# A change to a kernel

A Trainium2 kernel in raw Bass. Each change is traced through the code before it is run; then its result is given, and at the end why.

## The inputs

From the reference program:

~~~python
kernel_name = 'mk_macaron_d1_jaxref_r8_3e8491'
~~~

The reference program's inputs, by name, type and shape:

~~~text
L0_attn_x: float32 [8, 256, 256]
L0_attn_wq_idx: float32 [256, 2048]
L0_attn_wk_idx: float32 [256, 128]
L0_attn_w_iw: float32 [256, 16]
L0_attn_wq: float32 [256, 2048]
L0_attn_wk: float32 [256, 128]
L0_attn_wv: float32 [256, 128]
L0_attn_wo: float32 [2048, 256]
L0_ffn_gate_w: float32 [256, 8]
L0_ffn_w_gate: float32 [8, 256, 176]
L0_ffn_w_up: float32 [8, 256, 176]
L0_ffn_w_down: float32 [8, 176, 256]
L0_ffn_sw_gate: float32 [256, 352]
L0_ffn_sw_up: float32 [256, 352]
L0_ffn_sw_down: float32 [352, 256]
~~~

## The kernel

This version passes the check below. Parts that the changes do not touch are left out, as marked.

~~~python
import numpy as np
import concourse.bass as bass
import concourse.mybir as mybir
from collections import Counter
# ... lines 5 to 10 stand in the diff
NE = 8
HE = 176
NT = 39
BLOCK = 2432
PLACES = ([4608 + BLOCK * e for e in range(8)], [0, 2432, 4864, 8192, 10624, 13056, 16384, 18816])
ROOM = 2176
SPARE = NE * ROOM
BATCHES = (((0, 1), (2, 3)), ((0, 1), (2,), (3,)))
NEG = -1e30
MARK = -3e38
SCALE = float(128) ** -0.5
# ... lines 22 to 28 stand in the diff
        return [("split", q, eh, el) for q in names]
    def norm(key, g, at, eng):
# ... lines 31 to 45 stand in the diff
            if s < len(tasks):
# ... lines 47 to 55 left out
    def sparse(n, fills):
        yield ("turn_x", n, 0)
        yield ("turn_x", n, 1)
        for j in range(NT + 2):
            if j + 4 < NT:
                yield ("fetch", n, j + 4)
            if j < NT:
                yield ("hidden", n, j)
            if 0 <= j - 1 < NT:
                yield ("turn_g", n, j - 1)
            if j >= 2:
                yield ("sink", n, j - 2)
            if j + 2 < NT:
                yield ("turn_x", n, j + 2)
            yield from fills(j)
    def prefetch(n):
        return [("fetch", n, j) for j in range(4)]
# ... lines 73 to 98 stand in the diff
            yield from split("act", "dve", parts[15])
        if (s, late) == (9, 1):
# ... lines 101 to 108 stand in the diff
            if i and i <= len(names):
                yield from split("pool", "pool", names[i - 1])
            if i < len(names):
                yield from bring(names[i])
    yield from sparse(0, fill2)
# ... lines 114 to 140 stand in the diff
            yield ("rough", "a", 4, 8, 4)
# ... lines 142 to 158 left out
    left = []
    def begin_topk(g):
        left.extend((what, g, b, r) for b in range(2) for what, r in [("best", r) for r in range(4)] + [("mask", 0)])
# ... lines 162 to 191 left out
    def prepare(U):
        at = lambda g: [(p, "m1", 4 * g, 4, 4 * g) for p in ("stats", "rough", "moments")]
        if U in (33, 34, 35):
# ... lines 195 to 199 left out
        elif U in (44, 45, 46):
# ... lines 201 to 207 left out
        elif U == 49:
            yield ("logits", 1, 1, 0)
# ... lines 210 to 220 stand in the diff
                yield ("centre", "m1", 2, 8, "act")
            elif U == 60:
                yield ("flip", "m1", 2, 1, 2)
# ... lines 224 to 232 stand in the diff
        idx = gi < NG
        if 0 < u < 14 and idx:
# ... lines 235 to 285 left out
        if U in (34, 36, 38):
# ... lines 287 to 296 left out
    def fill4(s, late):
# ... lines 298 to 302 left out
        if (s, late) == (0, 0):
            yield from norm("m1", 3, 12, "dve")
# ... lines 305 to 328 stand in the diff
    return {"m0": (0, 1, 2, 3), "a": (0, 1, 1, 1), "q": (0, 0, 0, 1), "m1": (4, 5, 0, 1)}[key][g]
# ... lines 330 to 335 left out
    kind = st[0]
# ... lines 337 to 347 left out
    if kind in ("turn_x", "hidden", "turn_g", "sink"):
        return ({"turn_x": 0, "hidden": 2, "turn_g": 4, "sink": 6}[kind] + st[2] % 2,)
    if kind in ("project", "q"):
# ... lines 351 to 353 left out
    if kind in ("l", "scores"):
# ... lines 355 to 357 left out
    if kind in ("values", "flip_p"):
# ... lines 359 to 362 left out
def tally(stages):
    n, at, whole = Counter(), {}, {}
    left = {}
    for st in stages:
        at[st] = dict(n)
        kind = st[0]
        n[kind] += 1
        for b in banks(st):
            n["bank", b] += 1
        if kind == "split":
            n["hi", st[2]] += 1
            n["lo", st[3]] += 1
        if kind == "flip":
            n["flipped", buffer(st[1], st[2])] = 2 * n["flip"]
# ... lines 377 to 395 stand in the diff
    def wait_ge(self, sem, value):
        if value > self.had.get(sem.name, 0):
            self.e.wait_ge(sem, value)
            self.had[sem.name] = value
def macaron_kernel(nc, x, cst_in, row_in, gw_in, wsh_in, wex_in, wqi_in, ws_in, wiw_in, wq_in, wo_in, out):
# ... lines 401 to 404 left out
    u32 = mybir.dt.uint32
    ALU = mybir.AluOpType
# ... lines 407 to 413 stand in the diff
            return stack.enter_context(nc.sbuf_tensor(name, shape, dt))
        def dram(name, shape, dt=f32):
            return nc.dram_tensor(name, shape, dt, kind="Internal").ap()
        def carve(arena, o, shape):
            v = arena[:, o:o + int(np.prod(shape))]
            if len(shape) == 2:
                v = v.rearrange("p (a b) -> p a b", b=shape[1])
            elif len(shape) == 3:
                v = v.rearrange("p (a b c) -> p a b c", b=shape[1], c=shape[2])
            return v
        def f(ap):
# ... lines 425 to 436 stand in the diff
        onesb = sb("onesb", [128, 128], bf16)
        upperb = sb("upperb", [128, 128], bf16)
# ... lines 439 to 445 stand in the diff
        W2 = sb("W2", [128, 2, 16])
        gws = sb("gws", [128, 2, 2 * NE], f32r)
        wiws = sb("wiws", [128, 2, 2 * NH], f32r)
        PA = sb("PA", [128, 2816])
        st6 = sb("st", [128, 16, 6])
# ... lines 451 to 461 stand in the diff
                            ("ST2", (NE,)), ("OC", (2,)), ("MM", (NE, NE)), ("gw", (2, NE)), ("wiw", (2, NH)),
                            ("upper", (128,)), ("ROW", (120,))):
# ... lines 464 to 466 left out
        (LG, O1, O2, EX, MS, T1, T2, m1, m2, k1, m1x, ts8, NTI, NTF, BE, IB, DE, ST2, OC, MM, gw, wiw, upper,
# ... lines 468 to 487 stand in the diff
            W = [PA[:, 2048:2816], A("W", [128, 768])]
# ... lines 489 to 491 left out
            QIH = R1[:, 18944:19200].rearrange("p (b n) -> p b n", b=2)
            QIL = R1[:, 19200:19456].rearrange("p (b n) -> p b n", b=2)
            QH = R1[:, 19456:20480].rearrange("p (r b n) -> p r b n", r=4, b=2)
            QL = R1[:, 20480:21504].rearrange("p (r b n) -> p r b n", r=4, b=2)
            QF = A("QF", [128, 4, 2, 128])
            KF = A("KF", [128, 2, 128])
            KH, KL = A("KH", [128, GT], f32r), A("KL", [128, GT], f32r)
            VH, VL = A("VH", [128, 4, 128], f32r), A("VL", [128, 4, 128], f32r)
            M8 = A("M8", [128, 4, 8])
            NB, SM, RC = (A(q, [128, 2, 4]) for q in ("NB", "SM", "RC"))
            KIH, KIL = A("KIH", [128, GT], f32r), A("KIL", [128, GT], f32r)
            R = A("R", [128, 2, 384])
            IW = A("IW", [128, 4, NH])
# ... lines 505 to 527 stand in the diff
            what, k = name[0], name[-1]
# ... lines 529 to 541 left out
            src, arena = {"wq": (wq_in, R1), "wo": (wo_in, R1[:, 8192:16384])}[what]
# ... lines 543 to 545 left out
        for st in stages:
# ... lines 547 to 551 left out
                held[k] = st[1]
# ... lines 553 to 566 stand in the diff
            return S[f"full{landed[name][0]}"], 16 * landed[name][1]
# ... lines 568 to 570 left out
        LAST = [[st for st in stages if st[0] == "count" and st[1] == m][-1] for m in range(2)]
# ... lines 572 to 577 stand in the diff
            if c < 0:
                return S["bank2"], 0
            return drained(GU[c], 2 + c % 2)
        def x_split(key, g):
            return [drained(FLIP[key, g], b) for b in FLIP[key, g][3:5]]
# ... lines 583 to 850 left out
        def _(e):
# ... lines 852 to 854 left out
            for st in stages:
# ... lines 856 to 867 left out
                elif kind == "centre" and a[3] == "act":
# ... lines 869 to 873 left out
                    elif key == "q":
                        t.wait_ge(S["lo_pool"], n[("lo", "pool")])
                    elif (key, g) == ("m1", 1):
                        t.wait_ge(S["bias"], 16)
                        t.wait_ge(S["acc"], 256)
# ... lines 879 to 885 stand in the diff
                    name = a[0]
                    _, w, dst = weight(name)
                    t.wait_ge(*arrived(name))
                    if name[0] in ("wqi", "sm"):
                        t.wait_ge(S["sink"], NT)
# ... lines 891 to 900 stand in the diff
                    t.wait_ge(S["gu"], 2 * c + 1)
                    t.wait_ge(*tm_done(c - 2))
                    t.wait_ge(S["sink"], n.get("sink", 0))
                    e.activation(MOE[m].SM[:, s % 2, :], PS[s % 2][:, :], ACT.Silu).then_inc(S[f"bank{s % 2}"], 1)
# ... lines 905 to 1014 left out
        def _(e):
            t = Lane(e)
            own = [0]
            wrote = {}
            def then(ins):
                own[0] += 1
                ins.then_inc(S["dve"], 1)
                return own[0]
            def after(value):
                t.wait_ge(S["dve"], value)
            def tt(o, p, q, alu):
                return e.tensor_tensor(o, p, q, alu)
            def ts(o, i, p, q, o1, o2=ALU.bypass):
                return e.tensor_scalar(o, i, p, q, o1, o2) if q is not None else e.tensor_scalar(o, i, p, None, o1)
            for st in stages:
                kind, a, n = st[0], st[1:], at[st]
# ... lines 1031 to 1042 stand in the diff
                    t.wait_ge(S["ghi"], 2)
                    tt(wiws[:, :, NH:2 * NH], wiw, f(wiws[:, :, 0:NH]), ALU.subtract).then_inc(S["gates"], 1)
                elif kind == "stats":
                    key, first_, num, o = a
# ... lines 1047 to 1056 left out
                elif kind in ("rough", "moments"):
                    key, first_, num, o = a
# ... lines 1059 to 1077 left out
                        e.scalar_tensor_tensor(vn, mv[:, q, 0], -1.0, vy, ALU.mult, ALU.mult).then_inc(S["rstd"], 1)
                elif kind == "centre" and a[3] == "dve":
                    key, g, o, _ = a
                    t.wait_ge(S["rstd"], n["moments"])
                    t.wait_ge(S["xt"], n.get(("flipped", buffer(key, g)), 0))
                    if key == "a":
                        t.wait_ge(S["sct1"], 128)
# ... lines 1085 to 1091 stand in the diff
                    name = a[0]
                    _, w, dst = weight(name)
                    t.wait_ge(S["hi_" + a[1]], n.get(("hi", a[1]), 0) + 1)
                    tt(dst[:, w:2 * w], room(name, w), f(dst[:, 0:w]),
                       ALU.subtract).then_inc(S["lo_dve"], 1)
                elif kind == "flip":
                    key, g = a[0:2]
                    H, L = SLOTS[slot(key, g)]
                    for dc, bank in enumerate(a[2:4]):
                        t.wait_ge(S["xh"], 2 * n.get("flip", 0) + 1 + dc)
                        tt(L[:, dc, :], PS[bank][:, :], f(H[:, dc, :]), ALU.subtract).then_inc(S[f"bank{bank}"], 1)
                elif kind == "logits":
                    m, g, bank = a
                    t.wait_ge(S["gate"], n.get("logits", 0) + 1)
# ... lines 1106 to 1112 stand in the diff
                    after(c)
                    tt(LG[:, 4 * g:4 * g + 4, :], LG[:, 4 * g:4 * g + 4, :], two[:, :, 1, :], ALU.add).then_inc(
                        S[f"bank{bank}"], 1)
                elif kind in ("pick", "sel"):
                    m, q = a
                    groups = BATCHES[m][q]
                    o, num = 4 * groups[0], 4 * len(groups)
                    r = slice(o, o + num)
                    across = lambda v: v[:, r].rearrange("p (t o) -> p t o", o=1).to_broadcast([128, num, NE])
# ... lines 1122 to 1182 left out
                    e.tensor_copy(XI[:, 1, r], k1[:, r]).then_inc(S["xi"], 1)
# ... lines 1184 to 1209 left out
                elif kind == "offs":
                    m, bank = a
                    t.wait_ge(S["offp"], m + 1)
                    if m:
                        t.wait_ge(S["hid"], NT)
# ... lines 1215 to 1259 stand in the diff
                    bank = 2 + s % 2
# ... lines 1261 to 1272 left out
                elif kind == "down" and a[2] == 2:
                    m, g, i = a
                    t.wait_ge(S["down"], n.get("down", 0) + 1)
                    for b in range(2):
                        xs = X[:, 4 * g + 2 * b:4 * g + 2 * b + 2, :]
                        y = PS[4 + b][:, :].rearrange("p (t d) -> p t d", d=D)
                        t.wait_ge(S["xres"], max(wrote.get(4 * g + 2 * b, 0), wrote.get(4 * g + 2 * b + 1, 0)))
                        e.scalar_tensor_tensor(xs, y, 0.5, xs, ALU.mult, ALU.add).then_inc(S["xres"], 1)
# ... lines 1281 to 1287 left out
                elif kind == "hidden":
# ... lines 1289 to 1291 left out
                    t.wait_ge(S["sil"], c + 1)
# ... lines 1293 to 1300 stand in the diff
                    t.wait_ge(S["gth"], NT * m + j + 1)
                    tt(MOE[m].GTL[0:88, j % 2, :], PS[bank][0:88, 0:256], f(MOE[m].GTH[0:88, j % 2, :]),
                       ALU.subtract).then_inc(S[f"bank{bank}"], 1)
                elif kind == "sink" and a[1] % 2 == 1:
                    m, j = a
# ... lines 1306 to 1321 stand in the diff
                    for k in range(4):
                        t.wait_ge(S[f"yst{k}"], 16 * len(range(k, NT, 4)))
                elif kind == "second":
                    t.wait_ge(S["y"], 64)
                elif kind == "project":
                    which, g = a
                    c = n.get("project", 0)
                    XH, XL = ((KIH, KIL), (KH, KL))[which]
                    t.wait_ge(S["kh"], c + 1)
                    tt(XL[:, :], PS[0][:, :], f(XH[:, :]), ALU.subtract).then_inc(S["bank0"], 1)
                elif kind == "values":
                    c = n.get("values", 0)
                    for z in range(2):
                        src = PS[3 + z][:, :].rearrange("p (t l n) -> p t l n", t=2, l=2)
# ... lines 1336 to 1437 left out
                elif kind == "wo" and a[0] % 16 >= 14:
# ... lines 1439 to 1441 left out
                    xs = X[:, 4 * g + 2 * b:4 * g + 2 * b + 2, :]
# ... lines 1443 to 1446 left out
        def _(e):
            t = Lane(e)
            own = [0]
            def then(ins):
# ... lines 1451 to 1459 stand in the diff
                    m = a[0]
                    if m == 0:
# ... lines 1462 to 1474 stand in the diff
                    name, eh, el = a
                    _, w, dst = weight(name)
                    if eh == "pool":
# ... lines 1478 to 1486 left out
                        e.tensor_copy(dst[:, 0:w], room(name, w)).then_inc(S["hi_pool"], 1)
                    if el == "pool":
# ... lines 1489 to 1514 stand in the diff
                    t.wait_ge(S["y"], 64)
# ... lines 1516 to 1535 left out
        def _(e):
# ... lines 1537 to 1546 left out
            for st in stages:
# ... lines 1548 to 1555 left out
                elif kind == "bring":
                    src, w, _ = weight(a[0])
# ... lines 1558 to 1563 left out
                elif kind == "zfill":
                    m = a[0]
                    t.wait_ge(S["blank"], m + 1)
                    c = LAST[m]
# ... lines 1568 to 1575 stand in the diff
                        t.wait_ge(S[f"sct{g}"], 128 * (m + 1))
                    t.wait_ge(S["zf"], 144 * (m + 1))
# ... lines 1578 to 1596 stand in the diff
            for g in range(NG):
                t.wait_ge(S[f"out{g}"], 16)
def kernel(**inputs):
# ... lines 1600 to 1609 left out
    down = _np.concatenate([a["ffn_sw_down"], _np.zeros((32, D), a["ffn_sw_down"].dtype)], axis=0).reshape(3, 128, D)
# ... lines 1611 to 1619 left out
    row = _np.concatenate([less.reshape(64), ROOM * _np.arange(NE), NE - _np.arange(NE), _np.diff(PLACES[0]), [0],
                           _np.diff(PLACES[1]), [0], _np.zeros(24)])
# ... lines 1622 to 1627 stand in the diff
        "row_in": row.astype(_np.float32),
# ... lines 1629 to 1647 left out
~~~

## The check

Each version is built for the chip and then run in the instruction-level simulator with its race detector on. The run must end, and the outputs must be finite and agree with the reference within bounds. A version can fail by a data race, a semaphore race, a deadlock, NaN or inf, wrong values, a read of memory that it has not written, or a refusal by the build. The simulator fills memory that was never written with NaN and refuses most reads of bytes that still belong to an earlier tile.

## Change 1, to the kernel above

~~~diff
--- before.py
+++ after.py
@@ -5,6 +5,7 @@
 from contextlib import ExitStack
 T = 2048
 D = 256
+DW = D + 2
 NG = 4
 GT = 512
 NH = 16
@@ -22,7 +23,6 @@
 EPS = 1e-5
 TILES = [(b, h, 384 * b + 128 * h, 128 * (h + 1)) for b in range(2) for h in range(2)]
 def order():
-    pend = []
     def bring(*names):
         return [("bring", q) for q in names]
     def split(eh, el, *names):
@@ -31,15 +31,9 @@
         return [(p, key, 4 * g, 4, at) for p in ("stats", "rough", "moments")] + [("centre", key, g, at, eng)]
     def part(n, q):
         return ("ex", n, q // 2, q % 2)
-    def collect(n, *tiles):
-        pend.extend(tiles)
-        return [("collect", n, i) for i in tiles]
-    def add(n, k):
-        out = [("add", n, i) for i in pend[:k]]
-        del pend[:k]
-        return out
     def scatters(n, *groups):
-        return [("scatter", n, i) for g in groups for i in range(4 * g, 4 * g + 4)]
+        return [st for r in range(2) for g in groups for st in
+                [("tag", n, g, r)] + [("scatter", n, i, r) for i in range(4 * g, 4 * g + 4)]]
     def shared(n, groups, fills):
         tasks = [(g, i) for g in groups for i in range(3)]
         for s in range(len(tasks) + 2):
@@ -73,26 +67,26 @@
     parts = [part(0, q) for q in range(16)]
     yield from [("load", "x0"), ("load", "ident"), ("load", "gw"), ("load", "x1"), ("load", "iw")]
     yield from bring(("sh", 0, 0)) + [("load", "x2"), ("load", "upper"), ("load", "row0"), ("load", "x3")]
-    yield from bring(("sh", 0, 1), ("sh", 0, 2), *parts)
+    yield from bring(("sh", 0, 1), ("sh", 0, 2), *parts[:7])
     yield from [("stats", "m0", 0, 4, 0), ("stats", "m0", 4, 4, 4), ("rough", "m0", 0, 8, 0), ("moments", "m0", 0, 8, 0)]
     yield from split("act", "dve", ("sh", 0, 0)) + [("gates",), ("blank", 0)]
     yield from [("centre", "m0", 0, 0, "act"), ("centre", "m0", 1, 4, "act"), ("stats", "m0", 8, 4, 8)]
-    yield from [("flip", "m0", 0, 6, 7), ("flip", "m0", 1, 4, 5), ("stats", "m0", 12, 4, 12), ("rough", "m0", 8, 8, 8)]
+    yield from [("flip", "m0", 0, 6, 7), ("flip", "m0", 1, 4, 5)] + split("act", "dve", ("sh", 0, 1))
+    yield from [("stats", "m0", 12, 4, 12), ("rough", "m0", 8, 8, 8)]
     yield from [("moments", "m0", 8, 8, 8), ("centre", "m0", 2, 8, "act"), ("centre", "m0", 3, 12, "act")]
-    yield from [("logits", 0, 0, 6), ("logits", 0, 1, 7), ("pick", 0, 0), ("sel", 0, 0)]
+    yield from [("logits", 0, 0, 6), ("logits", 0, 1, 7), ("pick", 0, 0), ("sel", 0, 0), ("shift", 0, 0)]
+    yield from split("act", "dve", ("sh", 0, 2))
     def fill1(s, late):
         if (s, late) == (0, 0):
-            yield from [("count", 0, 0, 3), ("place", 0, 0, 3)] + scatters(0, 0, 1)
-            yield from [("flip", "m0", 2, 4, 5), ("flip", "m0", 3, 6, 7)] + split("act", "dve", ("sh", 0, 1))
+            yield from [("count", 0, 0, 3), ("place", 0, 0, 3), ("choose", 0, 0)] + scatters(0, 0, 1)
+            yield from [("flip", "m0", 2, 4, 5), ("flip", "m0", 3, 6, 7)]
         elif (s, late) == (1, 0):
-            yield from [("logits", 0, 2, 4), ("logits", 0, 3, 5), ("pick", 0, 1), ("sel", 0, 1)]
-            yield from split("act", "dve", ("sh", 0, 2), parts[0])
+            yield from [("logits", 0, 2, 4), ("logits", 0, 3, 5), ("pick", 0, 1), ("sel", 0, 1), ("shift", 0, 1)]
+            yield from split("act", "dve", parts[0])
         elif (s, late) == (2, 0):
-            yield from [("count", 0, 1, 6), ("place", 0, 1, 6)] + scatters(0, 2, 3) + [("tables", 0)]
+            yield from [("count", 0, 1, 6), ("place", 0, 1, 6), ("choose", 0, 1)] + scatters(0, 2, 3) + [("tables", 0)]
         elif (s, late) == (3, 0):
-            yield from [("offs", 0, 7), ("zfill", 0)]
-        elif (s, late) == (6, 0):
-            yield ("slots", 0)
+            yield from [("offs", 0, 7), ("zfill", 0)] + bring(*parts[7:])
         if 2 <= s < 9 and not late:
             yield from split("act", "dve", *parts[2 * s - 3:2 * s - 1])
         if (s, late) == (8, 1):
@@ -101,8 +95,6 @@
             yield from prefetch(0)
     yield from shared(0, [0, 2, 3], fill1)
     def fill2(j):
-        if j == 3:
-            yield ("choose", 0)
         names = [("sm", 0), ("sm", 1)] + [("wqi", k) for k in range(2, 8)]
         if j >= 6 and j % 4 == 2:
             i = (j - 6) // 4
@@ -114,27 +106,25 @@
     def fill3(s, late):
         if not late:
             if s == 0:
-                yield from collect(0, 0, 1, 2, 3)
+                yield from [("read", 0, 0, 0), ("read", 0, 0, 1)]
             rest = [("wqi", 0), ("wqi", 1), ("sm", 2)]
             if s < 3:
                 yield from bring(rest[s])
             if 1 <= s < 4:
                 yield from split("act", "dve", rest[s - 1])
-        elif s >= 2:
-            yield from add(0, 1 if s < 4 else 2)
+        if (s, late) == (2, 1):
+            yield from [("sum", 0, 0, 0), ("sum", 0, 0, 1)]
+        elif (s, late) == (3, 0):
+            yield from [("stats", "a", 0, 4, 0), ("rough", "a", 0, 4, 0), ("moments", "a", 0, 4, 0)]
+        elif (s, late) == (3, 1):
+            yield ("centre", "a", 0, 0, "act")
     yield from shared(0, [1], fill3)
-    yield from norm("a", 0, 0, "dve")
+    yield from [("gain", 0, g, r) for r in range(2) for g in (1, 2, 3)]
     yield ("attention",)
     yield from [("flip", "a", 0, 6, 7), ("project", 0, 0), ("iw", 0), ("qi", 0, 0)]
     def weigh(name):
         return bring(name) + split("pool", "pool", name)
     def early(h):
-        if h == 0:
-            yield from collect(0, 4)
-        if h < 11:
-            yield from collect(0, 5 + h)
-        if 1 <= h < 13:
-            yield from add(0, 1)
         if h in (5, 9):
             yield ("stats", "a", h - 1, 4, h - 1)
         if h == 10:
@@ -210,11 +200,11 @@
         elif U == 50:
             yield ("pick", 1, 0)
         elif U == 51:
-            yield ("sel", 1, 0)
+            yield from [("sel", 1, 0), ("shift", 1, 0)]
         elif U == 53:
-            yield from [("count", 1, 0, 0), ("place", 1, 0, 0)]
+            yield from [("count", 1, 0, 0), ("place", 1, 0, 0), ("choose", 1, 0)]
         elif 54 <= U < 62:
-            yield ("scatter", 1, U - 54)
+            yield from scatters(1, 0, 1)[5 * (U - 54) // 2:5 * (U - 53) // 2]
             if U in (54, 55, 56):
                 yield at(2)[U - 54]
             elif U == 59:
@@ -224,9 +214,9 @@
             elif U == 61:
                 yield ("logits", 1, 2, 0)
         elif U == 62:
-            yield from [("pick", 1, 1), ("sel", 1, 1)]
+            yield from [("pick", 1, 1), ("sel", 1, 1), ("shift", 1, 1)]
         elif U == 63:
-            yield from [("count", 1, 1, 0), ("place", 1, 1, 0)] + scatters(1, 2)
+            yield from [("count", 1, 1, 0), ("place", 1, 1, 0), ("choose", 1, 1)] + scatters(1, 2)
     for U in range(64):
         g, u = divmod(U, 16)
         gi, hi = divmod(U + 34, 16)
@@ -305,24 +295,21 @@
         elif (s, late) == (1, 1):
             yield ("flip", "m1", 3, 6, 7)
         elif (s, late) == (2, 0):
-            yield from [("logits", 1, 3, 6), ("pick", 1, 2), ("sel", 1, 2)]
+            yield from [("logits", 1, 3, 6), ("pick", 1, 2), ("sel", 1, 2), ("shift", 1, 2)]
         elif (s, late) == (3, 0):
-            yield from [("count", 1, 2, 7), ("place", 1, 2, 7)] + scatters(1, 3) + [("tables", 1)]
+            yield from [("count", 1, 2, 7), ("place", 1, 2, 7), ("choose", 1, 2)] + scatters(1, 3) + [("tables", 1)]
         elif (s, late) == (4, 0):
             yield from [("offs", 1, 6), ("zfill", 1)]
-        elif (s, late) == (5, 0):
-            yield ("slots", 1)
         elif (s, late) == (9, 1):
             yield from prefetch(1)
     yield from shared(1, [0, 1, 2], fill4)
-    yield from sparse(1, lambda j: [("choose", 1)] if j == 3 else [])
+    yield from sparse(1, lambda j: [])
+    yield from [("read", 1, g, r) for g in (0, 1) for r in range(2)]
     def fill5(s, late):
-        if late:
-            yield from collect(1, *range(4 * s, min(4 * s + 4, 16)))
-            if s:
-                yield from add(1, 4)
+        if late and s in (2, 3):
+            yield from [("sum", 1, s - 2, 0), ("sum", 1, s - 2, 1), ("read", 1, s, 0), ("read", 1, s, 1)]
     yield from shared(1, [3], fill5)
-    yield from add(1, 16)
+    yield from [("sum", 1, g, r) for g in (2, 3) for r in range(2)]
 def buffer(key, g):
     return {"m0": (0, 1, 2, 3), "a": (1, 1, 1, 1), "q": (4, 4, 4, 4), "m1": (1, 0, 1, 0)}[key][g]
 def slot(key, g):
@@ -377,19 +364,17 @@
         if kind == "centre":
             n["xn", st[4]] += 1
             n["read", st[3]] = (st[4], n["xn", st[4]])
-        if kind == "down" and st[3] == 2 or kind == "add":
-            n["xres"] += 2
+        if kind == "down" and st[3] == 2 or kind == "sum":
+            n["xres"] += 2 if kind == "down" else 1
             if kind == "down":
                 n["emptied"] = n["xres"]
-            g = st[2] if kind == "down" else st[2] // 4
-            left[st[1], g] = left.get((st[1], g), 0) + 1
-            if left[st[1], g] == 5:
-                whole[st[1], g] = n["xres"]
+            whole[st[1], st[2]] = n["xres"]
+            left[st[1], st[2]] = st
         if kind == "wo" and st[1] % 16 >= 14:
             n["xres"] += 1
             n["emptied"] = n["xres"]
             whole["a", st[1] // 16] = n["xres"]
-    return at, whole
+    return at, whole, left
 class Lane:
     def __init__(self, e):
         self.e, self.had = e, {}
@@ -407,7 +392,7 @@
     ACT = mybir.ActivationFunctionType
     AX = mybir.AxisListType
     stages = list(order())
-    at, whole = tally(stages)
+    at, whole, final = tally(stages)
     ctx = ExitStack()
     with ctx:
         def sb(name, shape, dt=f32, stack=ctx):
@@ -425,12 +410,12 @@
             return ap.bitcast(f32)
         X = sb("X", [128, 16, D])
         with ExitStack() as fs:
-            XN23 = sb("XN23", [128, 2, 4, D], f32, fs)
+            XN23 = sb("XN23", [128, 2, 4, DW], f32, fs)
         RT = sb("RT", [128, 7168], f32r)
         RR = sb("RR", [128, 24064], f32r)
         R1 = RR[:, 0:21504]
         stage = sb("stage", [128, 2, 768])
-        xn = sb("xn", [128, 4, D])
+        xn = sb("xn", [128, 4, DW])
         xh = sb("xh", [128, 2, 2, GT], f32r)
         xl = sb("xl", [128, 2, 2, GT], f32r)
         ident = sb("ident", [128, 128])
@@ -439,7 +424,7 @@
         SEL = sb("SEL", [128, 16, NE], bf16)
         TOT = sb("TOT", [128, 4, NE], bf16)
         XI = sb("XI", [128, 2, 16], u32)
-        YI = sb("YI", [128, 2, 16], u32)
+        IDX = sb("IDX", [128, 8], u32)
         OFF = sb("OFF", [1, NT], i32)
         ROWS = sb("ROWS", [1, NT], i32)
         CNTR = sb("CNTR", [1, NE], i32)
@@ -451,11 +436,11 @@
         mv = sb("mv", [128, 16, 2])
         nt = sb("nt", [128, 16, 4])
         PS = [ctx.enter_context(nc.psum_tensor(f"ps{i}", [128, 512], f32)) for i in range(8)]
-        XG = [dram(f"xg{n}", [SPARE + 128, D]) for n in range(2)]
-        YD = [dram(f"yd{n}", [128 * NT, D]) for n in range(2)]
-        XN = carve(PA, 0, (4, D))
+        XG = [dram(f"xg{n}", [SPARE + 128, DW]) for n in range(2)]
+        YR = [dram(f"yr{n}", [2 * T + 128, D]) for n in range(2)]
+        XN = carve(PA, 0, (4, DW))
         small = {}
-        b = 1024
+        b = 4 * DW
         for name, shape in (("LG", (16, NE)), ("O1", (16, NE)), ("O2", (16, NE)), ("EX", (16, NE)), ("MS", (16, NE)),
                             ("T1", (16, NE)), ("T2", (16, NE)), ("m1", (16,)), ("m2", (16,)), ("k1", (16,)), ("m1x", (16,)),
                             ("ts8", (NE,)), ("NTI", (NE,)), ("NTF", (NE,)), ("BE", (NE,)), ("IB", (NE,)), ("DE", (NE,)),
@@ -468,20 +453,23 @@
          ROW) = small.values()
         less, first, wt = ROW[:, 0:64], ROW[:, 64:72], ROW[:, 72:80]
         steps, pcol, p128 = [ROW[:, 80:88], ROW[:, 88:96]], ROW[:, 96:97], ROW[:, 97:98]
+        token = ROW[:, 98:114]
         class Work:
             def __init__(self, FA, RA):
                 F = lambda o, *shape: carve(FA, o, shape)
-                self.XF = F(0, 2304)
-                self.XS = [F(256 * k, D) for k in range(5)]
-                self.YS = F(1280, 4, D)
-                self.SM, self.TM = F(2304, 2, GT), F(3328, 2, GT)
-                self.S, self.G = F(2304, 2, 176), F(2656, 2, 176)
-                self.GA = F(0, 4, 2, D)
+                self.XF = F(0, 1536)
+                self.XS = [F(DW * k, DW) for k in range(5)]
+                self.YS = F(5 * DW, 4, D)
+                self.blank = F(1536, DW)
+                self.back = F(0, 4, D)
+                o = 5 * DW + 4 * D
+                self.SM, self.TM = F(o, 2, GT), F(o + 1024, 2, GT)
+                self.S, self.G = F(o, 2, 176), F(o + 352, 2, 176)
                 self.GH, self.GL = carve(RA, 0, (3, GT)), carve(RA, 1536, (3, GT))
                 self.XTH, self.XTL = carve(RA, 0, (3, D)), carve(RA, 768, (3, D))
                 self.GTH, self.GTL = carve(RA, 1536, (2, D)), carve(RA, 2048, (2, D))
         with ExitStack() as fs:
-            M0 = Work(sb("FA1", [128, 4352], f32, fs), sb("RA1", [128, 3072], f32r, fs))
+            M0 = Work(sb("FA1", [128, 4362], f32, fs), sb("RA1", [128, 3072], f32r, fs))
         with ExitStack() as fs:
             A = lambda name, shape, dt=f32: sb(name, shape, dt, fs)
             SP = A("SP", [128, 2, 2, 384])
@@ -505,23 +493,24 @@
             I, IM = PA[:, 0:768], PA[:, 768:1536]
             KIF, QIF = carve(PA, 1536, (2, 128)), carve(PA, 1792, (2, 128))
         with ExitStack() as fs:
-            M1 = Work(sb("FA", [128, 4352], f32, fs), sb("RA", [128, 3072], f32r, fs))
+            M1 = Work(sb("FA", [128, 4362], f32, fs), sb("RA", [128, 3072], f32r, fs))
         MOE = [M0, M1]
         SHELF = [stage[:, 0, :], stage[:, 1, :], M0.XF[:, 0:768], M0.XF[:, 768:1536]]
         NORMED = [XN, xn, XN23[:, 0], XN23[:, 1], carve(stage[:].rearrange("p a b -> p (a b)"), 0, (4, D))]
+        BACK = [[[M0.back, XN[:, :, 0:D]]], [[M1.back, XN[:, :, 0:D]], [xn[:, :, 0:D], NORMED[4]]]]
         SLOTS = [(xh[:, k], xl[:, k]) for k in range(2)]
         SLOTS += [(carve(a_, o, (2, GT)), carve(a_, o + 1024, (2, GT)))
-                  for a_, o in ((RT, 2048), (RT, 4096), (RT, 4608), (RR, 21504))]
+                  for a_, o in ((RT, 2064), (RT, 4112), (RT, 4608), (RR, 21504))]
         names = ["x0", "x1", "x2", "x3", "ident", "upper", "gw", "iwl", "row", "full0", "full1", "full2", "full3", "hi_act", "hi_pool",
-                 "lo_dve", "lo_pool", "ones", "upperb", "blank", "rstd", "xn_dve", "xn_act", "xn_pool", "xt", "xh",
-                 "ghi", "gates", "gate", "selected", "cnt", "xi", "cntr", "offc", "offp", "off", "yi", "shifted", "expd", "raised",
+                 "lo_dve", "lo_pool", "ones", "upperb", "blank", "zero", "rstd", "xn_dve", "xn_act", "xn_pool", "xt", "xh",
+                 "ghi", "gates", "gate", "selected", "cnt", "xi", "cntr", "offc", "offp", "off", "shifted", "expd", "raised", "idx",
                  "weights", *(f"sct{g}" for g in range(4)), "zf",
                  "gu", "gh",
                  "gl", "down", "xres", "tx", "xth", "hid", "sil", "tg", "gth", "sink", "kproj", "kf", "kh", "val",
                  "vr", "vh", "vl", "iwp", "qip", "qif", "qih", "lgp", "relu", "acc", "causal", "bias", "qp", "qf", "qh",
                  "sc", "exp", "rc", "scaled", "pt", "pth", "ov", "oh", "y", "dve", "pool",
                  *(f"bank{k}" for k in range(8)), *(f"xs{k}" for k in range(5)), *(f"yst{k}" for k in range(4)),
-                 *(f"ga{k}{r}" for k in range(4) for r in range(2)), *(f"out{g}" for g in range(4))]
+                 *(f"back{k}" for k in range(4)), *(f"gain{g}" for g in range(4)), *(f"out{g}" for g in range(4))]
         S = {q: ctx.enter_context(nc.semaphore(f"s_{q}")) for q in names}
         block = ctx.enter_context(nc.Block())
         def weight(name):
@@ -553,14 +542,17 @@
         def lo_of(name):
             eng, value = stored[name]
             return S["lo_" + eng], value
+        def span(m, q):
+            return slice(4 * BATCHES[m][q][0], 4 * BATCHES[m][q][-1] + 4)
         def fetches(n, j):
             k = j % 5
             return n * len(range(k, NT, 5)) + j // 5 + 1
         def stores(n, j):
             k = j % 4
             return n * len(range(k, NT, 4)) + j // 4 + 1
-        def collects(n, i):
-            return 4 * n + i // 4 + 1
+        def back(m, g, r):
+            k = 2 * (g % 2) + r
+            return BACK[m][g % 2][r], k, 1 + (m + g // 2 if k < 2 else g // 2)
         def room(name, w):
             return SHELF[landed[name][0]][:, 0:w]
         def arrived(name):
@@ -572,6 +564,10 @@
         OFFS = [st for st in stages if st[0] == "offs"]
         PLACED = {(st[1], g): at[st].get("place", 0) + 1 for st in stages if st[0] == "place" for g in BATCHES[st[1]][st[2]]}
         CENTRED = {st[1:3]: (S["xn_" + st[4]], at[st].get(("xn", st[4]), 0) + 1) for st in stages if st[0] == "centre"}
+        WEIGHED = {(st[1], g): at[st].get("choose", 0) + 1 for st in stages if st[0] == "choose"
+                   for g in BATCHES[st[1]][st[2]]}
+        def returned(m, g, r):
+            return YR[m][T * r + 512 * g:T * r + 512 * g + 512, :].rearrange("(t p) d -> p t d", p=128)
         def drained(st, bank):
             return S[f"bank{bank}"], at[st].get(("bank", bank), 0) + 1
         def tm_done(c):
@@ -879,7 +875,7 @@
                     elif (key, g) == ("m1", 2):
                         t.wait_ge(S["sct0"], 256)
                     for i in range(4):
-                        ins = e.activation(NORMED[buffer(key, g)][:, i, :], X[:, 4 * g + i, :], ACT.Identity,
+                        ins = e.activation(NORMED[buffer(key, g)][:, i, 0:D], X[:, 4 * g + i, :], ACT.Identity,
                                            bias=nt[:, o + i, 2:3], scale=nt[:, o + i, 3:4])
                     ins.then_inc(S["xn_act"], 1)
                 elif kind == "split" and a[1] == "act":
@@ -891,10 +887,11 @@
                     elif name[0] == "ex" and name[1] == 1:
                         t.wait_ge(S["y"], 64)
                     copy(dst[:, 0:w], room(name, w)).then_inc(S["hi_act"], 1)
-                elif kind == "choose":
-                    t.wait_ge(S["shifted"], a[0] + 1)
-                    e.activation(EX, EX, ACT.Exp).then_inc(S["expd"], 1)
-                    e.activation(m2, m2, ACT.Exp).then_inc(S["raised"], 1)
+                elif kind == "shift":
+                    r = span(*a)
+                    t.wait_ge(S["shifted"], n.get("shift", 0) + 1)
+                    e.activation(EX[:, r, :], EX[:, r, :], ACT.Exp).then_inc(S["expd"], 1)
+                    e.activation(m2[:, r], m2[:, r], ACT.Exp).then_inc(S["raised"], 1)
                 elif kind == "gu":
                     m, g, i = a
                     s, c = task(st), n.get("gu", 0)
@@ -1031,12 +1028,19 @@
                 def x_ready(key, g):
                     if key == "m0":
                         t.wait_ge(S[f"x{g}"], 16)
+                    elif key == "a" and g:
+                        t.wait_ge(S[f"gain{g}"], 32)
                     else:
                         t.wait_ge(S["xres"], whole[0 if key == "a" else "a", g])
                 if kind == "blank" and a[0] == 0:
                     then(e.memset(TOT[:, 0, :], 0.0))
                     t.wait_ge(S["upper"], 16)
                     e.tensor_copy(upperb[:], upper).then_inc(S["upperb"], 1)
+                if kind == "blank":
+                    m = a[0]
+                    t.wait_ge(S["zero"], m + 1)
+                    t.wait_ge(S["row"], 16 * (m + 1))
+                    ts(MOE[m].blank[:, D + 1:D + 2], pcol, float(2 * T), None, ALU.add).then_inc(S["blank"], 1)
                 elif kind == "gates":
                     t.wait_ge(S["ghi"], 1)
                     tt(gws[:, :, NE:2 * NE], gw, f(gws[:, :, 0:NE]), ALU.subtract).then_inc(S["gates"], 1)
@@ -1085,7 +1089,7 @@
                     elif key == "m1":
                         t.wait_ge(S["sct1"], 256)
                     for i in range(4):
-                        ins = e.tensor_scalar(NORMED[buffer(key, g)][:, i, :], X[:, 4 * g + i, :], mv[:, o + i, 0:1],
+                        ins = e.tensor_scalar(NORMED[buffer(key, g)][:, i, 0:D], X[:, 4 * g + i, :], mv[:, o + i, 0:1],
                                               nt[:, o + i, 3:4], ALU.subtract, ALU.mult)
                     ins.then_inc(S["xn_dve"], 1)
                 elif kind == "split" and a[2] == "dve":
@@ -1106,7 +1110,7 @@
                     if m:
                         t.wait_ge(S["lgp"], 128)
                         t.wait_ge(S["bias"], 16)
-                        t.wait_ge(S["weights"], 1)
+                        t.wait_ge(S["weights"], 2)
                     two = PS[bank][:, 0:64].rearrange("p (t k e) -> p t k e", k=2, e=NE)
                     t.wait_ge(S["dve"], own[0])
                     c = then(e.tensor_copy(LG[:, 4 * g:4 * g + 4, :], two[:, :, 0, :]))
@@ -1215,45 +1219,31 @@
                         t.wait_ge(S["xs3"], 16 * fetches(0, 38))
                     ts(OFF[:], PS[bank][0:1, 0:NT], float(PLACES[m][0]), None, ALU.add).then_inc(S["off"], 1)
                     e.tensor_copy(ROWS[:], PS[bank][0:1, 64:64 + NT]).then_inc(S[f"bank{bank}"], 1)
-                elif kind == "slots":
-                    m = a[0]
-                    spread = DE.rearrange("p (o e) -> p o e", o=1).to_broadcast([128, 16, NE])
-                    starts = first.rearrange("p (o e) -> p o e", o=1).to_broadcast([128, 16, NE])
-                    if m:
-                        for k in range(4):
-                            for r in range(2):
-                                t.wait_ge(S[f"ga{k}{r}"], 64)
+                elif kind == "shift":
+                    r = span(*a)
+                    num = r.stop - r.start
+                    across = lambda v: v[:, r].rearrange("p (t o) -> p t o", o=1).to_broadcast([128, num, NE])
                     after(own[0])
-                    c = then(tt(MS, MS, starts, ALU.subtract))
+                    c = then(tt(m2[:, r], m2[:, r], m1[:, r], ALU.subtract))
                     after(c)
-                    c = then(tt(MS, MS, spread, ALU.add))
-                    after(c)
-                    c1 = then(tt(T1, MS, O1, ALU.mult))
-                    c2 = then(tt(T2, MS, O2, ALU.mult))
-                    after(c1)
-                    c1 = then(e.tensor_reduce(m1x, T1, AX.X, ALU.add))
-                    after(c2)
-                    c2 = then(e.tensor_reduce(k1, T2, AX.X, ALU.add))
-                    after(c1)
-                    then(e.tensor_copy(YI[:, 0, :], m1x))
-                    after(c2)
-                    e.tensor_copy(YI[:, 1, :], k1).then_inc(S["yi"], 1)
+                    tt(EX[:, r, :], LG[:, r, :], across(m1), ALU.subtract).then_inc(S["shifted"], 1)
                 elif kind == "choose":
                     m = a[0]
-                    t.wait_ge(S["yi"], m + 1)
-                    across = lambda v: v.rearrange("p (t o) -> p t o", o=1).to_broadcast([128, 16, NE])
-                    c = then(tt(m2, m2, m1, ALU.subtract))
+                    r = span(*a)
+                    after(own[0])
+                    t.wait_ge(S["xi"], n["place"])
+                    if m:
+                        for g in range(4):
+                            t.wait_ge(S[f"sct{g}"], 128)
+                    t.wait_ge(S["expd"], n.get("choose", 0) + 1)
+                    c = then(e.tensor_reduce(k1[:, r], EX[:, r, :], AX.X, ALU.add))
                     after(c)
-                    tt(EX, LG, across(m1), ALU.subtract).then_inc(S["shifted"], 1)
-                    t.wait_ge(S["expd"], m + 1)
-                    c = then(e.tensor_reduce(k1, EX, AX.X, ALU.add))
+                    c = then(e.reciprocal(k1[:, r], k1[:, r]))
                     after(c)
-                    c = then(e.reciprocal(k1, k1))
+                    c = then(ts(W2[:, 0, r], k1[:, r], 0.5, None, ALU.mult))
                     after(c)
-                    c = then(ts(W2[:, 0, :], k1, 0.5, None, ALU.mult))
-                    after(c)
-                    t.wait_ge(S["raised"], m + 1)
-                    tt(W2[:, 1, :], W2[:, 0, :], m2, ALU.mult).then_inc(S["weights"], 1)
+                    t.wait_ge(S["raised"], n.get("choose", 0) + 1)
+                    tt(W2[:, 1, r], W2[:, 0, r], m2[:, r], ALU.mult).then_inc(S["weights"], 1)
                 elif kind == "gu":
                     m, g, i = a
                     s, c = task(st), n.get("gu", 0)
@@ -1293,8 +1283,9 @@
                     t.wait_ge(S["tg"], c - 1)
                     if j == 0:
                         t.wait_ge(*tm_done(n["gu"] - 1))
-                    tt(MOE[m].G[:, j % 2, :], MOE[m].S[:, j % 2, :], PS[bank][:, 176:352],
-                       ALU.mult).then_inc(S[f"bank{bank}"], 1)
+                    t.wait_ge(S[f"xs{j % 5}"], 16 * fetches(m, j))
+                    e.scalar_tensor_tensor(MOE[m].G[:, j % 2, :], MOE[m].S[:, j % 2, :], MOE[m].XS[j % 5][:, D:D + 1],
+                                           PS[bank][:, 176:352], ALU.mult, ALU.mult).then_inc(S[f"bank{bank}"], 1)
                 elif kind == "turn_g":
                     m, j = a
                     bank = 4 + j % 2
@@ -1306,16 +1297,15 @@
                     t.wait_ge(S["sink"], NT * m + j + 1)
                     t.wait_ge(S[f"yst{j % 4}"], 16 * (stores(m, j) - 1))
                     e.tensor_copy(MOE[m].YS[:, j % 4, :], PS[7][:, 0:256]).then_inc(S["bank7"], 1)
-                elif kind == "add":
-                    m, i = a
-                    k = i % 4
-                    t.wait_ge(S["weights"], m + 1)
-                    for r in range(2):
-                        t.wait_ge(S[f"ga{k}{r}"], 16 * collects(m, i))
-                        t.wait_ge(S["xres"], wrote.get(i, 0))
-                        e.scalar_tensor_tensor(X[:, i, :], MOE[m].GA[:, k, r, :], W2[:, r, i:i + 1], X[:, i, :],
-                                               ALU.mult, ALU.add).then_inc(S["xres"], 1)
-                        wrote[i] = n.get("xres", 0) + r + 1
+                elif kind == "sum":
+                    m, g, r = a
+                    src, k, fill = back(m, g, r)
+                    xs = X[:, 4 * g:4 * g + 4, :]
+                    t.wait_ge(S[f"back{k}"], 16 * fill)
+                    t.wait_ge(S["xres"], max(wrote.get(4 * g + i, 0) for i in range(4)))
+                    tt(xs, xs, src, ALU.add).then_inc(S["xres"], 1)
+                    for i in range(4):
+                        wrote[4 * g + i] = n["xres"] + 1
                 elif kind == "attention":
                     t.wait_ge(S["down"], n["down"])
                     t.wait_ge(S["gth"], NT)
@@ -1451,9 +1441,6 @@
                 own[0] += 1
                 ins.then_inc(S["pool"], 1)
                 t.wait_ge(S["pool"], own[0])
-            def gather(dst, src, idx):
-                return e.indirect_dma_start(out=dst, out_offset=None, in_=src,
-                                            in_offset=bass.IndirectOffsetOnAxis(ap=idx, axis=0))
             for st in stages:
                 kind, a, n = st[0], st[1:], at[st]
                 if kind == "blank":
@@ -1462,13 +1449,13 @@
                         e.memset(onesb[:], 1.0).then_inc(S["ones"], 1)
                     else:
                         t.wait_ge(S["y"], 64)
-                    e.memset(MOE[m].YS[:, 3, :], 0.0).then_inc(S["blank"], 1)
+                    e.memset(MOE[m].blank, 0.0).then_inc(S["zero"], 1)
                 elif kind == "centre" and a[3] == "pool":
                     key, g, o, _ = a
                     t.wait_ge(S["rstd"], n["moments"])
                     t.wait_ge(S["xt"], n.get(("flipped", buffer(key, g)), 0))
                     for i in range(4):
-                        ins = e.tensor_scalar(NORMED[buffer(key, g)][:, i, :], X[:, 4 * g + i, :], mv[:, o + i, 0:1],
+                        ins = e.tensor_scalar(NORMED[buffer(key, g)][:, i, 0:D], X[:, 4 * g + i, :], mv[:, o + i, 0:1],
                                               nt[:, o + i, 3:4], ALU.subtract, ALU.mult)
                     ins.then_inc(S["xn_pool"], 1)
                 elif kind == "split":
@@ -1489,26 +1476,44 @@
                         t.wait_ge(S["hi_" + eh], n.get(("hi", eh), 0) + 1)
                         e.tensor_tensor(dst[:, w:2 * w], room(name, w), f(dst[:, 0:w]),
                                         ALU.subtract).then_inc(S["lo_pool"], 1)
+                elif kind == "tag":
+                    m, g, r = a
+                    rows = NORMED[buffer(f"m{m}", g)]
+                    t.wait_ge(*CENTRED[f"m{m}", g])
+                    t.wait_ge(S["weights"], WEIGHED[m, g])
+                    t.wait_ge(S["row"], 16 * (m + 1))
+                    if r:
+                        t.wait_ge(S[f"sct{g}"], 128 * m + 64)
+                    then(e.tensor_copy(rows[:, :, D], W2[:, r, 4 * g:4 * g + 4]))
+                    then(e.tensor_scalar(rows[:, :, D + 1], token[:, 4 * g:4 * g + 4], float(T * r), None, ALU.add))
                 elif kind == "scatter":
-                    m, i = a
+                    m, i, r = a
                     g = i // 4
                     t.wait_ge(S["xi"], PLACED[m, g])
-                    t.wait_ge(*CENTRED[f"m{m}", g])
-                    for k in range(2):
-                        e.indirect_dma_start(
-                            out=XG[m], out_offset=bass.IndirectOffsetOnAxis(ap=XI[:, k, i:i + 1], axis=0),
-                            in_=NORMED[buffer(f"m{m}", g)][:, i % 4, :], in_offset=None).then_inc(S[f"sct{g}"], 16)
-                elif kind == "collect":
-                    m, i = a
-                    k = i % 4
-                    for b in range(4):
-                        t.wait_ge(S[f"yst{b}"], 16 * (m + 1) * len(range(b, NT, 4)))
-                    t.wait_ge(S["yi"], m + 1)
-                    t.wait_ge(S["sink"], NT * (m + 1))
-                    if i >= 4:
-                        t.wait_ge(S["xres"], at["add", m, i - 4]["xres"] + 2)
-                    for r in range(2):
-                        gather(MOE[m].GA[:, k, r, :], YD[m], YI[:, r, i:i + 1]).then_inc(S[f"ga{k}{r}"], 16)
+                    e.indirect_dma_start(
+                        out=XG[m], out_offset=bass.IndirectOffsetOnAxis(ap=XI[:, r, i:i + 1], axis=0),
+                        in_=NORMED[buffer(f"m{m}", g)][:, i % 4, :], in_offset=None).then_inc(S[f"sct{g}"], 16)
+                elif kind == "turn_x":
+                    m, j = a
+                    t.wait_ge(S[f"xs{j % 5}"], 16 * fetches(m, j))
+                    if j >= 8:
+                        t.wait_ge(S[f"yst{j % 4}"], 16 * stores(m, j - 8))
+                    e.tensor_copy(IDX[:, j % 8:j % 8 + 1], MOE[m].XS[j % 5][:, D + 1:DW]).then_inc(S["idx"], 1)
+                elif kind == "sink":
+                    m, j = a
+                    t.wait_ge(S["idx"], NT * m + j + 1)
+                    t.wait_ge(*drained(st, 6 + j % 2))
+                    e.indirect_dma_start(
+                        out=YR[m], out_offset=bass.IndirectOffsetOnAxis(ap=IDX[:, j % 8:j % 8 + 1], axis=0),
+                        in_=MOE[m].YS[:, j % 4, :], in_offset=None).then_inc(S[f"yst{j % 4}"], 16)
+                elif kind == "gain":
+                    m, g, r = a
+                    for k in range(4):
+                        t.wait_ge(S[f"yst{k}"], 16 * len(range(k, NT, 4)))
+                    t.wait_ge(S["xres"], whole[m, g])
+                    if r:
+                        t.wait_ge(S[f"gain{g}"], 16)
+                    e.dma_start(X[:, 4 * g:4 * g + 4, :], returned(m, g, r), accum_op=ALU.add).then_inc(S[f"gain{g}"], 16)
                 elif kind == "attention":
                     t.wait_ge(S["down"], n["down"])
                 elif kind == "second":
@@ -1568,8 +1573,8 @@
                     t.wait_ge(*drained(c, c[3]))
                     for x_ in range(NE):
                         row = e.value_load(CNTR[0:1, x_:x_ + 1], min_val=0, max_val=SPARE - 128)
-                        e.dma_start(XG[m][bass.ds(row, 128), :], MOE[m].YS[:, 3, :]).then_inc(S["zf"], 16)
-                    e.dma_start(XG[m][SPARE:SPARE + 128, :], MOE[m].YS[:, 3, :]).then_inc(S["zf"], 16)
+                        e.dma_start(XG[m][bass.ds(row, 128), :], MOE[m].blank).then_inc(S["zf"], 16)
+                    e.dma_start(XG[m][SPARE:SPARE + 128, :], MOE[m].blank).then_inc(S["zf"], 16)
                 elif kind == "fetch":
                     m, j = a
                     for g in range(4):
@@ -1578,19 +1583,29 @@
                     t.wait_ge(*drained(OFFS[m], OFFS[m][2]))
                     if j >= 5:
                         t.wait_ge(S["tx"], NT * m + j - 4)
+                        t.wait_ge(S["idx"], NT * m + j - 4)
+                        t.wait_ge(*drained(("hidden", m, j - 5), 2 + (j - 5) % 2))
                     if j == 0 and m == 0:
                         for name in landed:
                             if landed[name][0] >= 2:
                                 t.wait_ge(*lo_of(name))
                     row = e.value_load(ROWS[0:1, j:j + 1], min_val=0, max_val=SPARE)
                     e.dma_start(MOE[m].XS[j % 5], XG[m][bass.ds(row, 128), :]).then_inc(S[f"xs{j % 5}"], 16)
-                elif kind == "sink":
-                    m, j = a
-                    t.wait_ge(*drained(st, 6 + j % 2))
-                    e.dma_start(YD[m][128 * j:128 * j + 128, :], MOE[m].YS[:, j % 4, :]).then_inc(S[f"yst{j % 4}"], 16)
-                if kind in ("down", "add") and st[1] == 1:
-                    g = st[2] if kind == "down" else st[2] // 4
-                    if (kind == "add" or st[3] == 2) and whole[1, g] == n["xres"] + 2:
+                elif kind == "read":
+                    m, g, r = a
+                    dst, k, fill = back(m, g, r)
+                    for q in range(4):
+                        t.wait_ge(S[f"yst{q}"], 16 * (m + 1) * len(range(q, NT, 4)))
+                        t.wait_ge(S[f"sct{q}"], 128 * (m + 1))
+                    t.wait_ge(S["idx"], NT * (m + 1))
+                    t.wait_ge(S["sink"], NT * (m + 1))
+                    t.wait_ge(*drained(("hidden", m, NT - 1), 2 + (NT - 1) % 2))
+                    if g > 1:
+                        t.wait_ge(S["xres"], at["sum", m, g - 2, r]["xres"] + 1)
+                    e.dma_start(dst, returned(m, g, r)).then_inc(S[f"back{k}"], 16)
+                if kind in ("down", "sum") and st[1] == 1:
+                    g = st[2]
+                    if final[1, g] == st:
                         t.wait_ge(S["xres"], whole[1, g])
                         e.dma_start(out[512 * g:512 * g + 512, :].rearrange("(t p) d -> p t d", p=128),
                                     X[:, 4 * g:4 * g + 4, :]).then_inc(S[f"out{g}"], 16)
@@ -1622,6 +1637,7 @@
     row = _np.broadcast_to(row, (128, 120)).copy()
     row[:, 96] = _np.arange(128)
     row[:, 97] = 128 * _np.arange(128)
+    row[:, 98:114] = _np.arange(128)[:, None] + 128 * _np.arange(16)[None, :]
     arrays = {
         "x_in": a["attn_x"].reshape(T, D),
         "cst_in": _np.concatenate([_np.eye(128), _np.triu(_np.ones((128, 128)), 1)], axis=1).astype(_np.float32),
~~~

### Trace

1. Hunks in order.
- `DW = 258`.
- `collect`/`add` helpers removed; `scatters` yields `tag` plus four scatters per (r, g).
- Brings cut to `parts[:7]`, the rest at s=3; `shift`/`choose` per batch; `slots` removed.
- fill3: `read`, `sum`, centre "a" g0 moves to ACT; `gain` for g 1..3.
- Layer 1 gets the same stages without `gain`; fill5 uses `read`/`sum`.
- `tally`: `xres`, `whole`, `final`.
- `XN23`, `xn`, `XN`, `XG`, `XS` widen to DW; `IDX`, `YR` [4224, 256], `token`, `blank`, `back`, `BACK` new; SLOTS shift by 16.
- Semaphores `zero`, `idx`, `back*`, `gain*` added; `yi`, `ga*` removed.
- ACT: `shift`. DVE: blank tag, `shift`, `choose`, `hidden` with a scalar, `sum`.
- Pool: `tag`, scatter, `turn_x`, `sink` scatter, `gain`.
- SP: zfill source, fetch waits, `read`, output trigger. Host: `row[:, 98:114]`.

2. Layout, in floats per partition. In FA: XS 0..1290, YS 1290..2314, SM 2314..3338, TM 3338..4362, equal to the size 4362. `blank` 1536..1794 clears the shelves (0..1536) but lies in YS slots 0 and 1. Can a sink copy overwrite it under zfill? Every fetch waits `S["zf"], 144 * (m + 1)`, and sinks descend from fetches, so no. XN23 is 2064 floats and slot 2 starts at 2064; slot 3 ends at 6160 of 7168. The small tensors sum to 1378 and end at 2410 of 2816. SBUF use changes by only tens of bytes.

3. Stage order. `bring(parts[6])` precedes zfill on SP; parts 0..2 are split by s=2; `parts[7:]` follow zfill. The shelf assignment lines are left out. DVE `blank` waits `zero` 1 (Pool memset) and `row` 16 (row0 loaded earlier on SP). `scatters(1, 0, 1)` has 20 items; U=54 takes 0:2, U=58 10:12, U=59 12:15, U=61 17:20. The last g0 scatter is item 14, issued before the ACT centre that waits `sct0` 256 in U=59. No cycle appears.

4. `shift`/`choose`. `m2 - m1` is awaited by `after(c)` before the op that raises `shifted`, so ACT sees both. `choose` waits `xi` at `n["place"]` before rewriting `k1[:, r]`, which replaces the removed `yi` wait, then `expd` and `raised`. Layer 0 has two batches, matching `S["weights"], 2`. For m=1, `sct{g}` 128 covers the earlier tag reads of W2. The pick and sel bodies are left out.

5. `tag` and scatter. Columns 256 and 257 are written by two Pool ops, each awaited through `then`, before the scatter reads 258 columns. For r=1 the wait is `128 * m + 64`: exactly the four r=0 scatters, with none further issued. The total per g stays 128 per layer. Columns 0:256 come from the centre, awaited by `CENTRED`. Closed.

6. XS and IDX rings. Fetch 5 of layer 0 waits `tx` 1, `idx` 1 and the drain of hidden 0, which are all three readers of XS[0]; fetch 38 waits `idx` 34 and hidden 33, all earlier stages. `turn_x` 8 rewrites IDX column 0 after `yst0` ≥ 16·stores(0,0) = 16. Could store 4 fill that count? For odd j the YS copy waits `stores(m, j) - 1` first, so store j−4 starts after j−8 landed; the even branch is left out. `hidden` has one PSUM tensor input, which is legal.

7. `read`/`sum`. Fills: `back0`/`back1` reach 16 (m0 g0), 32 (m1 g0), 48 (m1 g2); `back2`/`back3` 16 and 32. The g2 and g3 reads wait the `xres` of the sum that emptied that buffer. `back` over XS 0..3 is held by `idx`, `sink` and hidden 38. All `yst` totals are awaited before YR is read. Rows T·r + token cover 0..4095 once each. `final[1, g]` is the r=1 sum for every g.

8. `gain`. The accumulate is issued from GpSimd, as the Trainium skill page "DMA: Bandwidth & Descriptors" requires. r=1 waits `gain{g}` 16, r=0 waits `whole[0, g]`, and `x_ready` waits 32. The two accumulates never overlap.

9. Centre "a" g0 on ACT loses the DVE branch's printed `sct1` 128 wait; the ACT lines for that key are left out. It is still behind statistics that wait on the sums, whose reads waited `sct{q}` 128.

10. Destinations of the sink scatter. Padding rows carry `pcol + 2 * T`, so index 4096+p. Within one tile these are unique. Across tiles they repeat: `XG[m][SPARE:SPARE + 128]` holds 4096..4223, and each expert's zfilled block starts at 4096. The 4096 assignments need 32 to 39 tiles; eight uneven counts near 512 typically give about 36, so tiles 36, 37, 38 fetch the spare block (`max_val=SPARE`). Tile 35, if partial, also writes row 4096 upward. The old sink wrote `YD[m][128 * j:128 * j + 128]`, disjoint per j.

11. Is sink 37 ordered after sink 36? It waits `idx` 38 and the drain of bank 7. That copy waits `sink` 38 and `yst1` ≥ 16·(stores(0,37) − 1) = 144, which is store 33. The `turn_x` wait on Pool names store j−8. No printed wait names `yst0` at 160, store 36's completion, until `read` and `gain`. The same DMA page states that two DMAs on one queue are not ordered and only the completion semaphore orders them. Sinks 36 and 37, and likewise 37 and 38, therefore write rows 4096..4223 of `yr0` with nothing between them. The values are zeros (gate weight 0) and the rows are never read, so outputs are unaffected; the accesses remain an unordered write pair in DRAM.

12. Weighing. No build refusal, deadlock, unwritten read or semaphore miscount follows from the printed lines. The one fault is the write-write pair on YR's dump rows, met at the end of layer 0's sparse loop on any schedule, provided one spare tile follows a partial tile or two spare tiles exist, which the counts make very likely. How the detector treats indirect writes from one queue, the Trainium skill does not say; that leaves room for a pass. The forecast is a data race on `yr0`.

Verdict before the run: it fails with a data race (chance of passing: 36 in 100).

### Result

The version failed with a data race.

~~~text
RaceCondition: Single-core race (core 0)
WRITE(yr0) without proper synchronization with prior op WRITE(yr0) that updates s_yst0 to 160, but this WRITE only waited on s_yst0 >= 144. Both are SDMA packets (numbered per (queue, engine) ring, over the whole run, in the order their producers registered them): prior is packet #68 on SWDGE queue 0 (qPoolDynamic) engine 3; current is packet #69 on SWDGE queue 0 (qPoolDynamic) engine 0: different SDMA engines of one queue, and nothing but a waited semaphore orders packets across engines. Remedy: wait the earlier DMA's semaphore before issuing the later one, or keep every packet of one destina [cut]
Prior Instruction I-18621 :  PL DMACopy out=[dt.float32@yr0_set:[[256, 4224], [1, 256]]] in=[dt.float32@FA1_set+1290:[[4362, 128], [1, 256]], dt.uint32@IDX_set+4:[[8, 128], [1, 1]], R[Pool_last_index_18619]] queue=qPoolDynamic mode=Copy oob_is_err=True cce_op=AluOpType.bypass single_packet=False ant_dge_precooked=False  update:S[s_yst0]+=16
Current Instruction I-18630 :  PL DMACopy out=[dt.float32@yr0_set:[[256, 4224], [1, 256]]] in=[dt.float32@FA1_set+1546:[[4362, 128], [1, 256]], dt.uint32@IDX_set+5:[[8, 128], [1, 1]], R[Pool_last_index_18628]] queue=qPoolDynamic mode=Copy oob_is_err=True cce_op=AluOpType.bypass single_packet=False ant_dge_precooked=False  update:S[s_yst1]+=16
~~~

## Trying a fix

Step 11 found this. The prior write, I-18621, takes s_yst0 to 160 and is sink 36; I-18630, from YS slot 1 with s_yst1 >= 144, is sink 37. Both hit the dump rows of yr0. Each sink must await its predecessor's store; this also covers padding of closely spaced partial tiles.

~~~diff
--- before.py
+++ after.py
@@ -1503,4 +1503,6 @@
                     m, j = a
                     t.wait_ge(S["idx"], NT * m + j + 1)
+                    if j:
+                        t.wait_ge(S[f"yst{(j - 1) % 4}"], 16 * stores(m, j - 1))
                     t.wait_ge(*drained(st, 6 + j % 2))
                     e.indirect_dma_start(
~~~

Sink 37 now waits for yst0 at 160, the full count of store 36, and every sink is chained likewise in both layers, so no two writes of one YR overlap. Each awaited store is already issued on Pool, so no cycle arises, and the counts are exact. Layer 0 then ends cleanly. The remaining risk lies in gain, attention and layer 1, which the first run never reached, where a left-out wait may have relied on the removed collects. Chance of passing: 66 in 100.

The patched version passed the check.

The pass confirms that chaining each sink to its predecessor's store removes the race and uncovers no second fault under this check; the patched version was not run on a chip. The message gives `s_yst0 >= 144` as what I-18630 had waited on; the try's `s_yst1 >= 144` is not in the message and comes from the odd YS copy's own wait, worked out in step 11. The forecast's worry about waits lost with the collects was a guess at left-out lines. The patch cures by adding more order than needed: "Each sink must await its predecessor's store" is too strong, since scatters without common rows need no such wait, and a dump region per tile would need none. It gives up the overlap of successive stores.

## Why change 1 failed

The Trainium skill page "DMA: Bandwidth & Descriptors" gives the rule: being on one queue does not order two DMAs that touch the same bytes; a wait on the first one's completion semaphore before the second is issued does. Before the change the sink wrote `YD[m][128 * j:128 * j + 128]`, disjoint for every tile, so stores in flight together needed no order. The new blank tag, `pcol` plus `float(2 * T)`, took that protection away.

On a chip (not run) the writes of the failing version would be equally unordered, but `returned` reads only rows below 4096, so the outputs are unharmed and only the checker objects.

The trace in hindsight. Steps 10 and 11 decided it and hold: padding rows share indices, and no printed wait names store 36's completion before sink 37. Step 1's "SLOTS shift by 16" is true of only two entries (2048 to 2064, 4096 to 4112; 4608 and 21504 stay). The result settles step 12's doubt: the detector reports indirect writes from one queue on different SDMA engines. Step 10's "about 36" tiles was an estimate; the first report at sinks 36 and 37 shows that both wrote common rows. The message's 144 is `yst0` (store 32), not the `yst1` 144 of step 11; it likely arrives through the left-out even branch of the YS copy. Steps 2 (small-tensor offsets), 3, 4, 6 and 9 rested partly on left-out lines; the patched version passes with those places unchanged.

To carry over. When a store to fixed disjoint rows becomes an indirect scatter, check where padding rows point: a dump index shared across tiles makes successive DMAs write the same rows, which a completion wait between them or separate dump regions for the stores that can be in flight together cures.
